# A change to a kernel

A Trainium2 kernel in raw Bass. Each change is traced through the code before it is run; then its result is given, and at the end why.

## The inputs

From the reference program:

~~~python
kernel_name = 'mk_conv_attn_hybrid_d2_conv_nchw512_r2_e1adaa'
~~~

The reference program's inputs, by name, type and shape:

~~~text
x: float32 [4, 256, 32, 32]
L0_conv_wk: float32 [128, 256]
L0_conv_bk: float32 [128]
L0_conv_wv: float32 [128, 256]
L0_conv_bv: float32 [128]
L0_conv_wq: float32 [128, 256]
L0_conv_bq: float32 [128]
L0_conv_wwg: float32 [128, 128]
L0_conv_bn1_g: float32 [128]
L0_conv_bn1_b: float32 [128]
L0_conv_bn1_m: float32 [128]
L0_conv_bn1_v: float32 [128]
L0_conv_wout: float32 [256, 128]
L0_conv_bout: float32 [256]
L0_conv_bn2_g: float32 [256]
L0_conv_bn2_b: float32 [256]
L0_conv_bn2_m: float32 [256]
L0_conv_bn2_v: float32 [256]
L1_attn_w_qkv: float32 [256, 768]
L1_attn_w_out: float32 [256, 256]
L1_attn_b_out: float32 [256]
L1_ffn_Wr: float32 [256, 8]
L1_ffn_W1: float32 [8, 256, 1024]
L1_ffn_b1: float32 [8, 1024]
L1_ffn_W2: float32 [8, 1024, 256]
L1_ffn_b2: float32 [8, 256]
~~~

## The kernel

This version passes the check below. Parts that the changes do not touch are left out, as marked.

~~~python
from contextlib import ExitStack
import concourse.bass as bass
from concourse import mybir
F32 = mybir.dt.float32
F16 = mybir.dt.float16
I32 = mybir.dt.int32
ALU = mybir.AluOpType
ACT = mybir.ActivationFunctionType
X_AXIS = mybir.AxisListType.X
P = 128
B, C, N = 4, 256, 1024
CC = C // P
NT = N // P
HALF = 512
# ... lines 15 to 18 left out
QK_ROWS = 3 * D
# ... lines 20 to 23 left out
assert (PAIRS - 1) % 6 == 0 and 2 * PAIRS + SINGLES >= (2 * B * N) // P + E - 1 and SINGLES > E and PAIRS % 2
TILES = PAIRS + SINGLES
WHOLE = B * 8 - 2
EARLY_MAX = (2 * (B - 1) * N - E * (TT - 1)) // TT
REGION = B * N + TT
# ... lines 29 to 34 stand in the diff
EPS = 1e-5
LOAD_GROUP = 16 * 7
LOAD_MAX = 16 * 2
QN = 256
UNITS = GROUPS * N // QN
# ... lines 40 to 60 left out
FREE = 1
PLACES = ("tk_made st_res1 pv_made fT_made st_v st_res0 rT_kept_v "
          "hs_kept st_out0 st_out1 st_out2 st_out3 f_kept qhi_kept qlo_kept vt_kept_a vt_kept_v idx_kept "
          "nrm_kept sum_kept y_kept f_out st_q0 st_q1 y_made y_out late_on")
# ... lines 65 to 73 left out
def pairs_through(n):
    return sum(not direct(m) for m in range(n + 1))
def rows_loaded(t):
    wide = sum(m < PAIRS for m in range(t % 2, t + 1, 2))
# ... lines 78 to 82 left out
def hybrid_block(nc, x, wk, bk, wv, bv, wq, bq, wwg, bn1_g, bn1_b, bn1_m, bn1_v, wout, bout,
# ... lines 84 to 89 left out
    q_hi_d, q_lo_d = scratch("q_hi_d", (B * C, N), F16), scratch("q_lo_d", (B * C, N), F16)
    k_hi_d, k_lo_d = scratch("k_hi_d", (B * C, N), F16), scratch("k_lo_d", (B * C, N), F16)
    v_d = scratch("v_d", (B * N, C), F32)
    res0_d = scratch("res0_d", (B * N, C), F32)
    res1_d = scratch("res1_d", (B * N + DUMP, C), F32)
    list_d = scratch("list_d", (E * REGION + TT, 3), I32)
    rows_d = scratch("rows_d", (B * N, ROW), F16)
    inv_d = scratch("inv_d", (2, GH, QN), F32)
    late_d = scratch("late_d", (P, LATE * WE), F16)
    with ctx:
        def sb(name, shape, dt):
            return ctx.enter_context(nc.sbuf_tensor(name, shape, dt))
        WB = sb("WB", [P, E, WE], F16)
        WORK = sb("WORK", [P, 17664], F32)
        PP = [ctx.enter_context(nc.psum_tensor(f"PP{i}", [P, 2 * HALF], F32)) for i in range(4)]
        identf = sb("identf", [P, P], F32)
        ident16 = sb("ident16", [P, P], F16)
        below16 = sb("below16", [P, P], F16)
        ones16 = sb("ones16", [P, P], F16)
# ... lines 109 to 116 left out
        vec = sb("vec", [P, 32], F32)
# ... lines 118 to 120 left out
        nmax = sb("nmax", [P, NT], F32)
        rsum = sb("rsum", [P, NT], F32)
        rinv = sb("rinv", [P, NT], F32)
        mxp = sb("mxp", [P, 2, 2, GH, 2], F32)
        mx = sb("mx", [P, 2 * GH], F32)
        nmr = sb("nmr", [2 * GH, P], F16)
# ... lines 127 to 135 left out
        held16 = sb("held16", [P, E], F16)
        chosen = sb("chosen", [P, E], F32)[:, :]
        pick16 = sb("pick16", [P, NT, E], F16)
# ... lines 139 to 143 left out
        def take(n):
            o[0] += n
            assert o[0] <= 17664
            return word_view(o[0] - n, n)
        X0 = take(2048).rearrange("p (c n) -> p c n", c=CC)
        QV = take(2048)
        qc, vc = [QV[:, i * N:(i + 1) * N].bitcast(F16).rearrange("p (s n) -> p s n", s=2) for i in range(2)]
        kT = take(1024)
        PA = take(3072)
# ... lines 153 to 158 stand in the diff
        y1 = PA[:, 0:N]
        lnT = PA[:, 0:2048].bitcast(F16).rearrange("p (c s n) -> p c s n", c=CC, s=2)
        wqkv_raw = PA[:, 0:1536].rearrange("p (c n) -> p c n", c=CC)
        tok = take(2048).rearrange("p (t c) -> p t c", t=NT)
        VT = tok
# ... lines 164 to 171 stand in the diff
        kwT = take(256).rearrange("p (c n) -> p c n", c=CC)
        woT = take(256).rearrange("p (c n) -> p c n", c=CC)
        kb = take(128)
        bob = take(256)
        wq_raw, wv_raw, wk_raw = tok[:, 0, :], tok[:, 1, :], tok[:, 2, :]
# ... lines 177 to 182 left out
        fill = QS[:, 0:3 * (E * REGION // P)].bitcast(I32).rearrange("p (j n) -> p j n", n=3)
        o[0] = 0
        stacked = "p (h n) -> p h n"
        QP = take(4096).bitcast(F16).rearrange("p (u h n) -> p u h n", u=2, h=GH)
        VV = [take(1024).rearrange("p (j d) -> p j d", j=NT)]
        KP = [None, take(2048).bitcast(F16).rearrange(stacked, h=GH)]
        OS = take(2048).rearrange("p (g n) -> p g n", g=GROUPS)
        t1 = take(2048).rearrange("p (t c) -> p t c", t=NT)
        VV.append(take(1024).rearrange("p (j d) -> p j d", j=NT))
        KP[0] = take(2048).bitcast(F16).rearrange(stacked, h=GH)
        wo_sb = take(CC * WIDE).rearrange("p (c n) -> p c n", c=CC)
        TABLE_AT = o[0] - CC * WIDE
        rows = word_view(17664 - NT * ROW // 2, NT * ROW // 2).bitcast(F16)\
            .rearrange("p (t s c) -> p t s c", t=NT, s=2)
        LATEW = WB[:, E - LATE:E, :].rearrange("p e n -> p (e n)")
        PR = [word[:, at:at + 8 * QN].rearrange("p (j h n) -> p j h n", j=2, h=GH) for word, at in
              ((WB[:, E - 3].bitcast(F32), 0), (WB[:, E - 3].bitcast(F32), 8 * QN), (WB[:, E - 2].bitcast(F32), 0))]
        PS = [WB[:, E - 2].bitcast(F32)[:, at:at + 4 * QN].rearrange("p (h n) -> p h n", h=GH)
              for at in (8 * QN, 12 * QN)]
        QM = WB[:, E - 1, 0:2 * N].rearrange("p (u n) -> p u n", u=2)
        KM = WB[:, E - 1, 2 * N:4 * N].rearrange("p (u n) -> p u n", u=2)
        AV = WB[:, E - 1, 4 * N:4 * N + 8 * QN].bitcast(F32).rearrange("p (u n) -> p u n", u=2)
        lnq = WB[:, E - 1, 4 * N + 8 * QN:WE].bitcast(F32).rearrange("p (t c) -> p t c", c=C)
        woTf = WB[:, E - 1, 4 * N:4 * N + 8 * P].bitcast(F32).rearrange("p (c i n) -> p c i n", c=CC, i=CC)
        o[0] = 0
        XS = [take(ROW) for _ in range(2)]
        xs = [a.bitcast(F16).rearrange("p (a s c) -> p a s c", a=2, s=2) for a in XS]
        xT = [take(512).bitcast(F16).rearrange("p (s n) -> p s n", s=4) for _ in range(2)]
        hid = take(2048).rearrange("p (k n) -> p k n", k=HC)
        split_f16 = "p (s k n) -> p s k n"
        hs = [take(2048).bitcast(F16).rearrange(split_f16, s=2, k=HC)]
        TB = take(1024)
        b2b = take(2048).rearrange("p (e c) -> p e c", e=E)
        take(2048)
        hs.append(take(2048).bitcast(F16).rearrange(split_f16, s=2, k=HC))
        ysb = [take(512).rearrange("p (a c) -> p a c", a=2) for _ in range(2)]
        assert o[0] <= TABLE_AT
        o[0] = TABLE_AT + CC * WIDE
        TC = take(752)
# ... lines 222 to 244 left out
        tf = [take(1024).rearrange("p (t c) -> p t c", t=4) for _ in range(2 * B)]
        ob = [take(1024).rearrange("p (c n) -> p c n", c=CC) for _ in range(4)]
        assert 17664 - NT * ROW // 2 >= PHASE_C
        SCORES = [PP[0][:, 0:HALF], PP[0][:, HALF:2 * HALF], PP[1][:, 0:HALF]]
        WEIGHED = PP[1][:, HALF:2 * HALF]
        TURNED = ((PP[1], (6, 7)), (PP[3], (3, 4, 5)), (PP[2], (0, 1, 2)))
        def turned_tokens(g):
            bank, of = TURNED[g]
            return bank[:, :].rearrange("p (c n) -> p c n", c=CC)[:, :, 0:len(of) * (P + E)]\
                .rearrange("p c (t n) -> p t c n", t=len(of)), slice(of[0], of[-1] + 1)
# ... lines 255 to 257 left out
        def slot_bank(before, k):
            odd = before % 2 if isinstance(before, int) else FIRST_SLOTS % 2
            return PP[2][:, (odd + k) % 2 * HALF:((odd + k) % 2 + 1) * HALF]
        def hidden_bank(k):
            return PP[k // 2 % 2][:, (k % 2) * HALF:(k % 2) * HALF + TT]
        def turned_bank(u):
            return PP[3][:, u * HALF:(u + 1) * HALF].bitcast(F16)
        S = {}
        def s(name):
# ... lines 267 to 273 stand in the diff
                     "vt_kept_a vt_kept_v res0_kept st_res0 st_v st_q0 st_q1 "
                     "ld_stage0 ld_stage1 split_hi split_lo st_last "
                     "ld_g0 ld_g1 ld_m0 ld_m1 sum_kept rstd_kept ld_nm mx_made mx_kept pair_kept ld_sum inv_kept st_inv ld_inv0 ld_inv1 st_made e_kept pv_made nrm_kept "
                     "c_made c_kept nm_kept nmr_kept ld_wo ld_res0 stat1_kept "
                     "sd1_kept ln1_kept hi_kept rows_kept rT_kept_v pick_kept "
# ... lines 279 to 285 left out
        BQ, BV, BK, G1, BB1, M1, V1, S1, BE1 = range(9)
# ... lines 287 to 289 left out
        def _(sp):
# ... lines 291 to 294 left out
            for dst, src in ((wq_raw, wq), (wv_raw, wv), (wk_raw, wk),
# ... lines 296 to 300 left out
                             (vec[:, BQ:BQ + 1], col(bq)), (vec[:, BV:BV + 1], col(bv)),
                             (vec[:, BK:BK + 1], col(bk)), (vec[:, G1:G1 + 1], col(bn1_g)),
                             (vec[:, BB1:BB1 + 1], col(bn1_b)), (vec[:, M1:M1 + 1], col(bn1_m)),
                             (vec[:, V1:V1 + 1], col(bn1_v)),
                             *((vec[:, at + c:at + c + 1], col(src[c * P:(c + 1) * P]))
                               for at, src in ((BO, bout), (G2, bn2_g), (BB2, bn2_b), (M2, bn2_m), (V2, bn2_v), (BA, b_out))
                               for c in range(CC))):
                sp.dma_start(dst, src).then_inc(s("ld_w"), 16)
# ... lines 309 to 319 left out
            def load_q(b, g, par):
                for r, src in enumerate((q_hi_d, q_hi_d, q_lo_d)):
                    part = src[bass.ds(b * C + g * P, P), :].rearrange("(h d) n -> d h n", d=D)
                    sp.dma_start(QP[r * D:(r + 1) * D, par], part).then_inc(s(f"ld_g{par}"), 16)
            def load_k(b, g, par):
                for r, src in enumerate((k_hi_d, k_lo_d, k_hi_d)):
                    part = src[bass.ds(b * C + g * P, P), :].rearrange("(h d) n -> d h n", d=D)
                    sp.dma_start(KP[par][r * D:(r + 1) * D], part).then_inc(s(f"ld_g{par}"), 16)
            def load_v(b, g, par):
                sp.dma_start(VV[par], v_d[bass.ds(b * N, N), g * P:(g + 1) * P]
# ... lines 330 to 335 left out
            def tokens(b, last):
# ... lines 337 to 342 left out
                if last:
                    sp.wait_ge(s("tk_made"), FREE + 3 * B)
                    for name, n in (("st_v", 16), ("st_q0", 64), ("st_q1", 64)):
# ... lines 346 to 349 left out
                sp.dma_start(res0_d[bass.ds(b * N, N), :].rearrange("(t p) c -> p t c", p=P), tok)\
# ... lines 351 to 363 left out
                sp.dma_start(v_d[bass.ds(b * N, N), :].rearrange("(t p) c -> p t c", p=P), VT)\
# ... lines 365 to 372 left out
            sp.wait_ge(s("st_q0"), FREE + 64 * B)
            sp.wait_ge(s("st_q1"), FREE + 64 * B)
# ... lines 375 to 381 left out
            def store_res1(tail, n):
                sp.wait_ge(s("stat1_kept"), n)
                sp.dma_start(res1_d[bass.ds(tail * N, N), :].rearrange("(t p) c -> p t c", p=P), t1)\
                  .then_inc(s("st_res1"), 16)
            def store_rows(tail, n):
                sp.wait_ge(s("rows_kept"), 4 * n)
                sp.dma_start(rows_d[tail * N:(tail + 1) * N, :].rearrange("(t p) n -> p t n", p=P),
# ... lines 389 to 399 left out
            def attend(b):
                first, last = b == 0, b == B - 1
                for k in range(UNITS):
# ... lines 403 to 436 left out
                    if k == 7:
# ... lines 438 to 441 left out
                        sp.dma_start(t1, res0_d[b * N:(b + 1) * N, :].rearrange("(t p) c -> p t c", p=P))\
# ... lines 443 to 483 left out
            for h in range(2 * B):
                sp.dma_start(tf[h], res1_d[h * HALF:(h + 1) * HALF, :].rearrange("(t p) c -> p t c", p=P))\
                  .then_inc(s(f"ld_f{h}"), 16)
            for h in range(2 * B):
                sp.wait_ge(s("f_out"), FREE + h + 1)
                sp.dma_start(ov[h // 2, :, :, (h % 2) * HALF:(h % 2 + 1) * HALF], ob[h % 4])\
# ... lines 490 to 493 left out
        def _(pool):
# ... lines 495 to 511 left out
            pool.sem_inc(s("pool_const"), 1)
# ... lines 513 to 526 left out
            per = E * REGION // P
            pool.iota(fill[:, :, 0], pattern=[[0, per]], base=0, channel_multiplier=0)
            pool.iota(fill[:, :, 1], pattern=[[1, per]], base=B * N, channel_multiplier=per - TT)
            pool.memset(fill[:, :, 2], 0)
            pool.drain()
# ... lines 532 to 538 stand in the diff
                pool.wait_ge(s("split_lo"), i + 1)
                if i + 2 < len(parts):
                    load_part(i + 2)
                if i == 4 * LATE - 1:
                    pool.dma_start(late_d[:, :], LATEW).then_inc(s("st_last"), 16)
            for name, n in (("st_v", 16), ("st_q0", 64), ("st_q1", 64), ("st_res0", 16)):
# ... lines 545 to 550 left out
            for k in range(B * N // TT):
# ... lines 552 to 567 left out
            def normalise(n):
                u = n % UNITS
                here = slice(u % 4 * QN, (u % 4 + 1) * QN)
                pool.wait_ge(s(f"ld_inv{n % 2}"), 16 * (n // 2 + 1))
                pool.tensor_tensor(OS[:, u // 4, here], AV[:, n % 2, 0:QN], AV[:, n % 2, QN:2 * QN], ALU.mult)\
                    .then_inc(s("nrm_kept"), 1)
            def tail_low(n, part):
                here, ring = slice(2 * part, 2 * part + 2), slice(2 * part % 4, 2 * part % 4 + 2)
                pool.wait_ge(s("hi_kept"), 4 * (n - 1) + part + 1)
                pool.tensor_tensor(rows[:, here, 1, :], lnq[:, ring], rows[:, here, 0, :], ALU.subtract)\
# ... lines 578 to 587 left out
            for n in range(B * STEPS):
# ... lines 589 to 593 left out
                if b and t in SCATTER_AT:
                    i = SCATTER_AT.index(t)
                    pool.wait_ge(s("pv_made"), FREE + n - 1)
                    scatter(b, range(2 * i, 2 * i + 2))
                if b and t - 1 in HIGH_AT:
                    tail_low(b, HIGH_AT.index(t - 1))
            def gather(t):
# ... lines 601 to 605 left out
                for a in range(2 if wide else 1):
                    pool.indirect_dma_start(
                        xs[t % 2][:, a].rearrange("p s c -> p (s c)"), None, rows_d[0:(B if t >= EARLY else B - 1) * N, :],
# ... lines 609 to 640 left out
        def _(act):
            act.wait_ge(s("dve_prep"), 1)
            act.activation(vec[:, 24:27], vec[:, 24:27], ACT.Sqrt).then_inc(s("act_prep"), 1)
            act.wait_ge(s("dve_prep"), 2)
            def keep_q(n):
                act.wait_ge(s("q_made"), n + 1)
                act.activation(qc[:, 0], PP[0][:, :], ACT.Identity, bias=vec[:, BQ:BQ + 1]).then_inc(s("q_kept"), 1)
            def keep_v(n):
                act.wait_ge(s("v_made"), n + 1)
                act.activation(vc[:, 0], PP[1][:, :], ACT.Identity, bias=vec[:, BV:BV + 1]).then_inc(s("v_kept"), 1)
            def split_weights(b, i):
                w = stage[:, i % 2, :]
                e = (b * 2 + (E - LATE + i // 4)) % E
                at = (i % 2) * HID + (0 if i % 4 < 2 else 2 * CC * HID)
                act.wait_ge(s(f"ld_stage{i % 2}"), 16 * (b * 4 + (i // 2 + 1)))
                hi = WB[:, bass.ds(e, 1), at:at + HID].rearrange("p o n -> p (o n)")
# ... lines 657 to 671 stand in the diff
                       .then_inc(s("x1_kept"), 1)
                act.wait_ge(s("st_v"), FREE + b * 16)
                for g in (1, 0, 2):
                    made, of = turned_tokens(g)
                    if g == 1:
                        act.wait_ge(s("tk_made"), FREE + b * 3 + 2)
                    else:
                        act.wait_ge(s("bst_kept"), b * 2 + (1 if g == 0 else 2))
                    act.activation(tok[:, of].rearrange("p t (c n) -> p t c n", c=CC), made[:, :, :, 0:P], ACT.Copy)
                    act.activation(lgp[:, :, of].rearrange("p c t e -> p t c e"), made[:, :, :, P:P + E], ACT.Copy)\
                       .then_inc(s("tk_kept_a"), 1)
                act.wait_ge(s("stat_kept"), b + 1)
                act.activation(small[:, 2], small[:, 1], ACT.Sqrt).then_inc(s("sd_kept"), 1)
# ... lines 685 to 691 stand in the diff
                for u in range(4):
                    act.wait_ge(s("qk_made"), b * 4 + (u + 1))
                    if u >= 2:
# ... lines 695 to 702 stand in the diff
                               scale=1.0 / WSCALE)\
                   .then_inc(s("vt_kept_a"), 1)
            keep_q(0)
            keep_v(0)
            for b in range(B):
# ... lines 708 to 711 left out
            def tail_norm(t, n):
# ... lines 713 to 716 left out
                op = act.activation(lnq[:, t % 4], t1[:, t], ACT.Identity,
                                    bias=small[:, 4, t:t + 1], scale=small[:, 3, t:t + 1])
                if t % 2:
                    op.then_inc(s("ln1_kept"), 1)
            def tail_high(part, n, src):
# ... lines 722 to 724 left out
                act.activation(rows[:, 2 * part:2 * part + 2, 0, :], src, ACT.Copy).then_inc(s("hi_kept"), 1)
            def keep_sums(n):
# ... lines 727 to 729 left out
                act.activation(AV[:, n % 2], WEIGHED, ACT.Copy).then_inc(s("sum_kept"), 1)
            def tail_gate(n):
                act.wait_ge(s("pick_kept"), n)
                act.activation(rs[:, 2], rs[:, 2], ACT.Exp).then_inc(s("gexp_kept"), 1)
            def attend(b):
                for t in range(STEPS):
# ... lines 736 to 738 left out
                    for c in range(4):
                        m = 4 * n + c
                        act.wait_ge(s("st_made"), m + 1)
                        act.activation(PR[n % 3][:, c // 2, c % 2 * 2:c % 2 * 2 + 2], SCORES[m % 3]
                                       .rearrange("p (h n) -> p h n", h=2), ACT.Exp).then_inc(s("e_kept"), 1)
# ... lines 744 to 749 left out
                    if t in NORM_AT:
                        tail_norm(NORM_AT.index(t), b)
                    if t in HIGH_AT:
                        part = HIGH_AT.index(t)
# ... lines 754 to 768 left out
            def norm_pair(part):
                for t in (2 * part, 2 * part + 1):
                    op = act.activation(t1[:, t], t1[:, t], ACT.Identity,
                                        bias=small[:, 4, t:t + 1], scale=small[:, 3, t:t + 1])
                op.then_inc(s("ln1_kept"), 1)
                tail_high(part, B, t1[:, 2 * part:2 * part + 2])
            def gelus(t):
                width = TT if t < PAIRS else P
                e = act.value_load(tile_e[0:1, t:t + 1], min_val=0, max_val=E - 1)
                for k in range(HC):
# ... lines 779 to 781 left out
                    act.activation(hid[:, k, 0:width], hidden_bank(k)[:, 0:width], ACT.Gelu,
                                   bias=b1c[:, bass.ds(e, 1), k], scale=1.0 / WSCALE)\
# ... lines 784 to 795 left out
            for h in range(2 * B):
# ... lines 797 to 799 left out
                act.activation(ob[u], PP[u][:, :].rearrange("p (c n) -> p c n", c=CC), ACT.Copy)\
                   .then_inc(s("f_out"), 1)
        @block.tensor
        def _(pe):
            def product(dst, pairs, sem_name=None):
                for n, (lhsT, rhs) in enumerate(pairs):
                    mm = pe.matmul(dst, lhsT, rhs, start=(n == 0), stop=(n == len(pairs) - 1))
                if sem_name:
                    mm.then_inc(s(sem_name), 1)
            pe.wait_ge(s("pool_const"), 1)
            pe.wait_ge(s("ld_w"), 16 * LOADS)
            for c in range(CC):
                cols = slice(c * P, (c + 1) * P)
# ... lines 813 to 816 left out
            pe.transpose(PP[0][:, 768:896], wwg_raw, identf[:, :]).then_inc(s("pe_prep"), 1)
            pe.wait_ge(s("dve_prep"), 1)
# ... lines 819 to 822 left out
            product(PP[1][:, 512:640], [(bkr, wwgT)], "pe_prep")
            pe.wait_ge(s("dve_prep"), 2)
            def halves(dst, w, src, sem_name):
                for h in range(2):
                    n = slice(h * HALF, (h + 1) * HALF)
                    product(dst[:, n], [(w(c), src[:, c, n]) for c in range(CC)],
                            sem_name if h else None)
            def project_half(n, dst, w, c):
                for h in range(2):
                    here = slice(h * HALF, (h + 1) * HALF)
                    mm = pe.matmul(dst[:, here], w[:, c], XB[n][:, c, here], start=(c == 0), stop=(c == CC - 1))
                return mm
            def project_q(n, c):
# ... lines 836 to 840 left out
                mm = project_half(n, PP[0], wqT, c)
                if c == CC - 1:
                    mm.then_inc(s("q_made"), 1)
            def project_v(n):
                if n:
                    pe.wait_ge(s("tk_kept_a"), 3 * n - 1)
                for c in range(CC):
                    mm = project_half(n, PP[1], wvT, c)
                mm.then_inc(s("v_made"), 1)
            def project_k(n):
                if n:
                    pe.wait_ge(s("tk_kept_a"), 3 * n)
                for t in range(NT):
                    at = slice(t * P, (t + 1) * P)
                    product(PP[2][:, at], [(XB[n][:, c, at], kwT[:, c]) for c in range(CC)],
                            "k_made" if t == NT - 1 else None)
            def tokens(b, last):
                def scores(i):
                    if i == 0:
                        pe.wait_ge(s("q_low"), b + 1)
                        pe.wait_ge(s("v_low"), b + 1)
# ... lines 862 to 866 left out
                    elif i >= 3:
                        pe.wait_ge(s("exp_kept"), b * NT + (i - 2))
                    for h in range(2):
                        product(PP[i % 3][:, h * HALF:(h + 1) * HALF],
                                [(vc[:, sv, i * P:(i + 1) * P], qc[:, sq, h * HALF:(h + 1) * HALF])
# ... lines 872 to 885 stand in the diff
                for i in range(NT):
                    if i + 3 < NT:
                        scores(i + 3)
                    weigh(i)
                for c in range(CC):
                    for h in range(2):
                        pe.wait_ge(s("y1_kept"), b * 2 + (h + 1))
                        product(PP[c][:, h * HALF:(h + 1) * HALF], [(woT[:, c], y1[:, h * HALF:(h + 1) * HALF])],
# ... lines 894 to 896 left out
                for c in range(CC):
                    pe.wait_ge(s("x1_kept"), b * 2 + (c + 1))
                    for g in (0, 1, 2) if c else (2, 1, 0):
# ... lines 900 to 902 left out
                        for i, t in enumerate(TURNED[g][1]):
                            mm = pe.matmul(made[:, i, c], XB[b][:, c, t * P:(t + 1) * P], idw[:, c],
                                           start=True, stop=True)
                        if c == CC - 1:
                            mm.then_inc(s("tk_made"), 1)
                if not last:
# ... lines 909 to 911 left out
                    pe.wait_ge(s("q_low"), b + 2)
                    pe.wait_ge(s("v_low"), b + 2)
                for c in range(CC):
                    for t in range(NT):
                        pe.wait_ge(s("ln_kept"), b * NT + (t + 1)) if c == 0 else None
                        mm = pe.transpose(PP[c][:, t * P:(t + 1) * P], ln[:, t, c * P:(c + 1) * P], identf[:, :])
                    mm.then_inc(s("lnT_made"), 1)
# ... lines 919 to 921 left out
                for u in range(4):
                    for w, d in ((0, 0), (1, 0), (0, 1)):
                        if u == 0 and d:
                            pe.wait_ge(s("lnT_kept_v"), b * 2 + 2)
                        for c in range(CC):
                            for h in range(2):
                                here = slice(h * HALF, (h + 1) * HALF)
                                mm = pe.matmul(PP[(u + 2) % 4][:, here], wqkv16[:, w, c, u * P:(u + 1) * P],
                                               lnT[:, c, d, here], start=(w + d + c == 0),
                                               stop=(d == 1 and c == CC - 1))
                    mm.then_inc(s("qk_made"), 1)
# ... lines 933 to 957 left out
            def max_group(n, b, before):
# ... lines 959 to 965 left out
                for h in range(GH):
                    rows_at = slice(h * D, (h + 1) * D)
                    mm = pe.matmul(PP[2 + h // 2][:, h % 2 * HALF:(h % 2 + 1) * HALF], QM[rows_at, g, at:at + P],
                                   KM[rows_at, g, k * HALF:(k + 1) * HALF], start=True, stop=True)
                mm.then_inc(s("mx_made"), 1)
# ... lines 971 to 975 left out
            def tail_project(t, b, before, n):
# ... lines 977 to 981 left out
                tok_at = slice(t * P, (t + 1) * P)
                product(bank[:, 0:WIDE], [(OS[:, k, tok_at], wo_sb[:, k]) for k in range(CC)], "c_made")
            def tail_ranks(b, before, n):
# ... lines 985 to 991 left out
                for t in range(NT):
                    mm = pe.matmul(bank[:, t * E:(t + 1) * E], ones16[:, :], held16[:, :],
                                   start=False, stop=(t == NT - 1))
                mm.then_inc(s("c_made"), 1)
# ... lines 996 to 1009 left out
            def sum_heads(n):
                into = lambda h: WEIGHED[h * D:(h + 1) * D, QN:2 * QN]
                if direct(n):
                    for i in range(2):
                        for h in range(GH):
                            mm = pe.matmul(into(h), onesf[:, :], PR[n % 3][:, i, h], start=False,
                                           stop=(n % 4 == 3 and i == 1), skip_group_check=True)
                else:
                    pe.wait_ge(s("pair_kept"), pairs_through(n))
                    for h in range(GH):
                        mm = pe.matmul(into(h), onesf[:, :], PS[n % 2][:, h], start=False,
                                       stop=(n % 4 == 3), skip_group_check=True)
                mm.then_inc(s("pv_made"), 1)
            def score_chunk(n, c):
# ... lines 1024 to 1027 left out
                for i in range(2):
                    h = c % 2 * 2 + i
                    mm = pe.matmul(SCORES[m % 3][:, i * QN:(i + 1) * QN], KP[g][0:QK_ROWS + 1, h, j * P:(j + 1) * P],
                                   QP[0:QK_ROWS + 1, g, h, q:q + QN], start=(i == 0), stop=True,
                                   skip_group_check=True)
                mm.then_inc(s("st_made"), 1)
            def attend(b):
# ... lines 1035 to 1037 left out
                for t in range(STEPS):
# ... lines 1039 to 1057 left out
                    if not first:
                        if t in PROJECT_AT:
                            tail_project(PROJECT_AT.index(t), b, before, b)
# ... lines 1061 to 1070 left out
            for c in range(CC):
                for i in range(CC):
                    mm = pe.transpose(PP[1][:, (2 * c + i) * P:(2 * c + i + 1) * P],
                                      wo_sb[:, i, c * P:(c + 1) * P], identf[:, :])
            mm.then_inc(s("wT_made"), 1)
            pe.wait_ge(s("wT_kept"), 1)
            for i in range(CC):
                product(PP[1][:, HALF + i * E:HALF + (i + 1) * E], [(woTf[:, c, i], wrc[:, c]) for c in range(CC)],
# ... lines 1079 to 1093 left out
            def turn(t, u, n_load, wide=True):
# ... lines 1095 to 1097 left out
                for q in range(4):
                    for a in range(2 if wide else 1):
                        at = q * TT + a * P
                        mm = pe.transpose(turned_bank(u)[:, at:at + P],
                                          xs[u][:, a, q // 2, (q % 2) * P:(q % 2 + 1) * P], ident16[:, :])
                mm.then_inc(s("xT_made"), 1)
# ... lines 1104 to 1119 left out
            def second(t, u, e, wide=True, after=None):
# ... lines 1121 to 1123 left out
                for a in halves:
                    pairs = [(hs[u][:, d, k, a * P:(a + 1) * P], weights(e, 2 * CC * HID + (w * HC + k) * C, C))
                             for w, d in MEET for k in range(HC)]
                    for n, (lhsT, rhs) in enumerate(pairs):
                        mm = pe.matmul(PP[2][:, u * HALF + a * C:u * HALF + (a + 1) * C], lhsT, rhs,
                                       start=(n == 0), stop=(n == len(pairs) - 1))
                        if after is not None and a == 0 and n == 15:
                            later = expert(slice(after, after + 1))
                mm.then_inc(s("y_made"), 1)
# ... lines 1133 to 1135 left out
            e_past, e_now = None, expert(slice(0, 1))
            for t in range(TILES + 1):
# ... lines 1138 to 1145 left out
                if t == 1:
                    pe.wait_ge(s("idx_kept"), FREE + B)
                    product(PP[2][:, HALF:HALF + E], [(ones16[:, :], held16[:, :])], "cnt_made")
# ... lines 1149 to 1155 left out
                elif t + 1 < TILES:
                    e_next = expert(slice(1, 2))
                e_past, e_now = e_now, e_next
            for h in range(2 * B):
# ... lines 1160 to 1163 left out
                for c in range(CC):
                    for t in range(4):
                        mm = pe.transpose(PP[u][:, c * HALF + t * P:c * HALF + (t + 1) * P],
                                          tf[h][:, t, c * P:(c + 1) * P], identf[:, :])
                mm.then_inc(s("fT_made"), 1)
        @block.vector
        def _(dve):
# ... lines 1171 to 1174 left out
            dve.wait_ge(s("ld_w"), 16 * LOADS)
            dve.memset(ones_all, 1.0).then_inc(s("ones_kept"), 1)
            dve.wait_ge(s("pe_prep"), 1)
# ... lines 1178 to 1182 left out
            dve.tensor_scalar(bkr, identf[:, :], 0.0, vec[:, BK:BK + 1], ALU.mult, ALU.add)
            dve.tensor_scalar(vec[:, 24:25], vec[:, V1:V1 + 1], EPS, None, ALU.add)
            dve.tensor_scalar(vec[:, 25:27], vec[:, V2:V2 + 2], EPS, None, ALU.add)
            dve.memset(held16[:, :], 0.0)
            dve.drain()
            dve.sem_inc(s("dve_prep"), 1)
            dve.wait_ge(s("act_prep"), 1)
            dve.reciprocal(vec[:, 27:30], vec[:, 24:27])
            dve.drain()
            dve.tensor_tensor(vec[:, S1:S1 + 1], vec[:, 27:28], vec[:, G1:G1 + 1], ALU.mult)
            dve.tensor_tensor(vec[:, S2:S2 + 2], vec[:, 28:30], vec[:, G2:G2 + 2], ALU.mult)
            dve.tensor_tensor(vec[:, BO:BO + 2], vec[:, BO:BO + 2], vec[:, M2:M2 + 2], ALU.subtract)
            dve.drain()
            dve.tensor_tensor(vec[:, M1:M1 + 1], vec[:, M1:M1 + 1], vec[:, S1:S1 + 1], ALU.mult)
            dve.tensor_tensor(vec[:, BO:BO + 2], vec[:, BO:BO + 2], vec[:, S2:S2 + 2], ALU.mult)
# ... lines 1198 to 1203 stand in the diff
            dve.tensor_scalar(wmean[:, :], PP[1][:, 640:640 + E], -1.0 / C, None, ALU.mult)
            dve.drain()
            dve.sem_inc(s("dve_prep"), 1)
            dve.tensor_copy(idw[:, :, 0:P], identf[:, :].unsqueeze(1).broadcast_to((P, CC, P)))
            dve.tensor_tensor(idw[:, :, P:P + E], wr_raw, wmean[:, :].unsqueeze(1).broadcast_to((P, CC, E)), ALU.add)
            dve.tensor_tensor(wrc[:, :, :], wr_raw, wmean[:, :].unsqueeze(1).broadcast_to((P, CC, E)), ALU.add)
            dve.drain()
            for c in range(CC):
                op = dve.tensor_scalar(wr_bob[:, c], wrc[:, c], vec[:, BA + c:BA + c + 1], None, ALU.mult)
# ... lines 1213 to 1215 left out
            dve.scalar_tensor_tensor(out=wqkv16[:, 1], in0=wqkv_raw, scalar=WSCALE, in1=wqkv16[:, 0],
                                     op0=ALU.mult, op1=ALU.subtract)
# ... lines 1218 to 1230 left out
            def low_halves(n):
                for made, to, at, name in ((PP[0], qc, BQ, "q"), (PP[1], vc, BV, "v")):
                    dve.wait_ge(s(f"{name}_kept"), n + 1)
                    dve.scalar_tensor_tensor(out=to[:, 1], in0=made[:, :], scalar=vec[:, at:at + 1], in1=to[:, 0],
                                             op0=ALU.add, op1=ALU.subtract).then_inc(s(f"{name}_low"), 1)
            def keep_k(n):
                low_halves(n)
                dve.wait_ge(s("k_made"), n + 1)
                dve.tensor_tensor(kT.rearrange("p (t o) -> p t o", t=NT), PP[2][:, :]
                                  .rearrange("p (t o) -> p t o", t=NT),
                                  kb.unsqueeze(1).broadcast_to((P, NT, P)), ALU.add).then_inc(s("k_kept"), 1)
# ... lines 1242 to 1253 stand in the diff
                       .then_inc(s("max_kept"), 1)
                    if i:
                        scale_keys(i - 1)
                scale_keys(NT - 1)
                dve.wait_ge(s("av_made"), b * NT + NT)
                for h in range(2):
                    n = slice(h * HALF, (h + 1) * HALF)
                    dve.tensor_scalar(y1[:, n], PP[3][:, n], vec[:, S1:S1 + 1], vec[:, BE1:BE1 + 1],
                                      ALU.mult, ALU.add).then_inc(s("y1_kept"), 1)
                for c in range(CC):
                    dve.wait_ge(s("cv_made"), b * 2 + (c + 1))
                    dve.scalar_tensor_tensor(out=XB[b][:, c], in0=PP[c][:, :], scalar=vec[:, S2 + c:S2 + c + 1],
                                             in1=XB[b][:, c], op0=ALU.mult, op1=ALU.add).then_inc(s("cv_kept"), 1)
                for g in (0, 2, 1):
# ... lines 1268 to 1272 left out
                    for i, t in enumerate(TURNED[g][1]):
                        op = dve.bn_stats(bst[:, t], made[:, i, :, 0:P])
                    if g != 1:
                        op.then_inc(s("bst_kept"), 1)
# ... lines 1277 to 1281 left out
                dve.wait_ge(s("st_q0"), FREE + b * 64)
                dve.wait_ge(s("st_q1"), FREE + b * 64)
                dve.wait_ge(s("tk_kept_a"), 3 * b + 3)
                for t in range(NT):
                    dve.tensor_scalar(ln[:, t], tok[:, t], mv[:, t, 0:1], small[:, 3, t:t + 1],
                                      ALU.subtract, ALU.mult).then_inc(s("ln_kept"), 1)
# ... lines 1288 to 1292 left out
                for c in range(CC):
                    dve.wait_ge(s("lnT_kept_a"), b * 2 + (c + 1))
                    dve.tensor_tensor(lnT[:, c, 1], PP[c][:, :], lnT[:, c, 0], ALU.subtract)\
# ... lines 1296 to 1299 left out
                for u in range(4):
                    dve.wait_ge(s("qhi_kept"), FREE + b * 4 + (u + 1))
                    dve.scalar_tensor_tensor(out=qs[:, u % 2, 1], in0=PP[(u + 2) % 4][:, :],
                                             scalar=(C ** -0.5 if u < 2 else 1.0) / WSCALE, in1=qs[:, u % 2, 0],
                                             op0=ALU.mult, op1=ALU.subtract).then_inc(s("qlo_kept"), 1)
# ... lines 1305 to 1321 left out
            def reduce_group(n, b):
                _, _, k = group_place(n)
# ... lines 1324 to 1353 left out
            def tail_pick(part, n):
# ... lines 1355 to 1371 left out
                elif part == 3:
                    dve.tensor_tensor(val, val, per_expert(w8[:, :], NT), ALU.mult)
                    dve.tensor_tensor(rs[:, 2], rs[:, 1], rs[:, 0], ALU.subtract)
# ... lines 1375 to 1402 left out
            def tail_gates(tail, n):
                here = slice(tail * NT, (tail + 1) * NT)
# ... lines 1405 to 1451 left out
            def finish_unit(n):
                u = n % UNITS
                here = slice(u % 4 * QN, (u % 4 + 1) * QN)
# ... lines 1455 to 1519 left out
            def split_hidden(t, u, wide=True):
                width = TT if wide else P
                for j in range(HC // 2):
# ... lines 1523 to 1526 left out
                    dve.tensor_tensor(hs[u][:, 1, k, 0:width], hid[:, k, 0:width], hs[u][:, 0, k, 0:width],
                                      ALU.subtract).then_inc(s("hs_kept"), 1)
# ... lines 1529 to 1666 left out
            def tail_low(part):
                here = slice(2 * part, 2 * part + 2)
# ... lines 1669 to 1687 left out
            for t in range(TILES):
# ... lines 1689 to 1696 left out
                if t == 0:
                    dve.wait_ge(s("cnt_made"), 1)
                    dve.tensor_copy(cnt3, PP[2][:, HALF:HALF + E]).then_inc(s("cnt_kept"), 1)
# ... lines 1700 to 1732 left out
~~~

## The check

Each version is built for the chip and then run in the instruction-level simulator with its race detector on. The run must end, and the outputs must be finite and agree with the reference within bounds. A version can fail by a data race, a semaphore race, a deadlock, NaN or inf, wrong values, a read of memory that it has not written, or a refusal by the build. The simulator fills memory that was never written with NaN and refuses most reads of bytes that still belong to an earlier tile. The race detector takes semaphore waits and drains, with what follows from them, as order. Queue order serves between TensorE's matmuls and transposes, except in the row-tile case below; on another engine it does not order a compute instruction's write after an earlier compute instruction's read, whatever the distance. It also counts as data races, when nothing orders them, two engines on one PSUM bank and 32-partition quadrant, reads included; two matmuls from different row tiles of one tiling mode into one bank and quadrant; and two Pool instructions in which different Q7 cores both read or both write the same 16 partitions, the cores being counted from each operand's start partition. A wait on an engine's compute instruction covers its earlier compute instructions. Most reads of SBUF or PSUM bytes last written under another tensor's name are refused, padding included.

## Change 1, to the kernel above

~~~diff
--- before.py
+++ after.py
@@ -29,6 +29,8 @@
 TABLE = TILES
 LOADS = 28
 WSCALE = 64.0
+KSCALE = 256.0
+REST_BY_VECTOR = (3, 7)
 MSCALE = 64.0
 WE = 8192
 BIG = 3.0e38
@@ -153,6 +155,8 @@
         prob = [PA[:, i * N:(i + 1) * N] for i in range(3)]
         SPARE = WB[:, E - LATE - 1].bitcast(F32)
         prob.append(SPARE[:, 2 * N:3 * N])
+        halved = "p (s n) -> p s n"
+        prob = [a.bitcast(F16).rearrange(halved, s=2) for a in prob]
         planes = "p (c n) -> p c n"
         XB = [X0, SPARE[:, 0:2 * N].rearrange(planes, c=CC), X0,
               WB[:, E - LATE].bitcast(F32)[:, 0:2 * N].rearrange(planes, c=CC)]
@@ -164,8 +168,10 @@
         QS = take(2048)
         ln = QS.rearrange("p (t c) -> p t c", t=NT)
         qs = QS.bitcast(F16).rearrange("p (u s n) -> p u s n", u=2, s=2)
+        expo = [QS[:, i * N:(i + 1) * N] for i in range(2)]
         stage = take(2048).rearrange("p (u n) -> p u n", u=2)
-        kTs = [take(P) for _ in range(3)] + [SPARE[:, 3 * N:3 * N + P]]
+        kTs = [a.bitcast(F16).rearrange(halved, s=2)
+               for a in [take(P) for _ in range(3)] + [SPARE[:, 3 * N:3 * N + P]]]
         wqkv16 = take(1536).bitcast(F16).rearrange("p (s c n) -> p s c n", s=2, c=CC)
         wqT = take(256).rearrange("p (c n) -> p c n", c=CC)
         wvT = take(256).rearrange("p (c n) -> p c n", c=CC)
@@ -267,7 +273,7 @@
             if name not in S:
                 S[name] = sem(name)
             return S[name]
-        for name in ("q_low v_low ld_w ld_x0 ld_x1 ld_y0 ld_y1 bst_kept pool_const pe_prep dve_prep act_prep "
+        for name in ("q_low v_low ld_w ld_x0 ld_x1 ld_y0 ld_y1 bst_kept hi_on lo_pool lo_dve pool_const pe_prep dve_prep act_prep "
                      "q_made v_made k_made q_kept v_kept k_kept sc_made max_kept exp_kept ks_kept "
                      "av_made y1_kept cv_made cv_kept x1_kept tk_made tk_kept_a stat_kept "
                      "sd_kept ln_kept lnT_made lnT_kept_a lnT_kept_v qk_made qhi_kept qlo_kept vt_made "
@@ -532,7 +538,15 @@
             pool.dma_start(list_d[0:E * REGION, :].rearrange("(p j) n -> p j n", p=P), fill).then_inc(s("st_zero"), 16)
             pool.dma_start(list_d[E * REGION:, :].rearrange("(o j) n -> o j n", o=1), fill[0:1, 0:TT])\
                 .then_inc(s("st_zero"), 16)
+            def low_exponentials(b, i):
+                pool.wait_ge(s("hi_on"), b * NT + i + 1)
+                if i >= 4:
+                    pool.wait_ge(s("av_made"), b * NT + (i - 3))
+                pool.tensor_tensor(prob[i % 4][:, 1], expo[i % 2], prob[i % 4][:, 0], ALU.subtract)\
+                    .then_inc(s("lo_pool"), 1)
             for i, (e, _, at, gap) in enumerate(parts):
+                for k in {0: (0, 1, 2), 1: (4, 5, 6)}.get(i % 8, ()):
+                    low_exponentials(i // 8, k)
                 hi, lo = WB[:, e, at:at + HID], WB[:, e, at + gap:at + gap + HID]
                 pool.wait_ge(s("split_hi"), i + 1)
                 pool.tensor_tensor(lo, stage[:, i % 2, :], hi, ALU.subtract).then_inc(s("split_lo"), 1)
@@ -657,15 +671,26 @@
                 act.activation(hi, w, ACT.Copy, scale=WSCALE)
                 act.activation(w, w, ACT.Copy, scale=WSCALE).then_inc(s("split_hi"), 1)
             def tokens(b, last):
+                def rests(n):
+                    late = sum(i <= n for i in REST_BY_VECTOR)
+                    act.wait_ge(s("lo_pool"), b * (NT - 2) + n + 1 - late)
+                    if late or b:
+                        act.wait_ge(s("lo_dve"), b * 2 + late)
+                if b:
+                    act.wait_ge(s("st_q0"), FREE + b * 64)
+                    act.wait_ge(s("st_q1"), FREE + b * 64)
                 for i in range(NT):
                     act.wait_ge(s("max_kept"), b * NT + (i + 1))
+                    if i >= 2:
+                        rests(i - 2)
+                    act.activation(expo[i % 2], PP[i % 3][:, :], ACT.Exp, bias=nmax[:, i:i + 1],
+                                   accum_out=rsum[:, i:i + 1]).then_inc(s("exp_kept"), 1)
                     if i >= 4:
                         act.wait_ge(s("av_made"), b * NT + (i - 3))
-                    act.activation(prob[i % 4], PP[i % 3][:, :], ACT.Exp, bias=nmax[:, i:i + 1],
-                                   accum_out=rsum[:, i:i + 1]).then_inc(s("exp_kept"), 1)
-                    if i % 2 == 0:
-                        split_weights(b, i // 2)
-                split_weights(b, 4)
+                    act.activation(prob[i % 4][:, 0], expo[i % 2], ACT.Copy).then_inc(s("hi_on"), 1)
+                    if i == 2:
+                        split_weights(b, 0)
+                split_weights(b, 1)
                 for c in range(CC):
                     act.wait_ge(s("cv_kept"), b * 2 + (c + 1))
                     act.activation(XB[b][:, c], XB[b][:, c], ACT.Relu, bias=vec[:, BE2 + c:BE2 + c + 1])\
@@ -685,7 +710,8 @@
                 if not last:
                     keep_q(b + 1)
                     keep_v(b + 1)
-                split_weights(b, 5)
+                split_weights(b, 2)
+                split_weights(b, 3)
                 for c in range(CC):
                     act.wait_ge(s("lnT_made"), b * 2 + (c + 1))
                     act.activation(lnT[:, c, 0], PP[c][:, :], ACT.Copy).then_inc(s("lnT_kept_a"), 1)
@@ -695,8 +721,7 @@
                         act.wait_ge(s(f"st_q{u % 2}"), FREE + b * 64 + 32)
                     act.activation(qs[:, u % 2, 0], PP[(u + 2) % 4][:, :], ACT.Copy,
                                    scale=(C ** -0.5 if u < 2 else 1.0) / WSCALE).then_inc(s("qhi_kept"), 1)
-                    if u < 2:
-                        split_weights(b, 6 + u)
+                    split_weights(b, 4 + u)
                 act.wait_ge(s("vt_made"), b * 2 + 1)
                 act.wait_ge(s("st_res0"), FREE + b * 16 + 16)
                 act.activation(VT[:, 0:4], PP[2][:, :].rearrange("p (t c) -> p t c", t=4), ACT.Copy,
@@ -872,14 +897,19 @@
                                  for sv, sq in ((0, 0), (0, 1), (1, 0))],
                                 "sc_made" if h else None)
                 def weigh(i):
-                    pe.wait_ge(s("exp_kept"), b * NT + (i + 1))
+                    pe.wait_ge(s("hi_on"), b * NT + (i + 1))
                     pe.wait_ge(s("ks_kept"), b * NT + (i + 1))
+                    if i in REST_BY_VECTOR:
+                        pe.wait_ge(s("lo_dve"), b * 2 + REST_BY_VECTOR.index(i) + 1)
+                    else:
+                        pe.wait_ge(s("lo_pool"), b * (NT - 2) + i + 1 - (i > 3))
                     if i == 0:
                         pe.wait_ge(s("vt_kept_v"), FREE + b)
                     for h in range(2):
-                        mm = pe.matmul(PP[3][:, h * HALF:(h + 1) * HALF], kTs[i % 4],
-                                       prob[i % 4][:, h * HALF:(h + 1) * HALF],
-                                       start=(i == 0), stop=(i == NT - 1))
+                        here = slice(h * HALF, (h + 1) * HALF)
+                        for n, (sk, sp) in enumerate(((0, 0), (0, 1), (1, 0))):
+                            mm = pe.matmul(PP[3][:, here], kTs[i % 4][:, sk], prob[i % 4][:, sp, here],
+                                           start=(i + n == 0), stop=(i == NT - 1 and n == 2))
                     mm.then_inc(s("av_made"), 1)
                 for i in range(3):
                     scores(i)
@@ -1198,6 +1228,7 @@
             dve.drain()
             dve.tensor_tensor(vec[:, BE1:BE1 + 1], vec[:, BB1:BB1 + 1], vec[:, M1:M1 + 1], ALU.subtract)
             dve.tensor_tensor(vec[:, BE2:BE2 + 2], vec[:, BO:BO + 2], vec[:, BB2:BB2 + 2], ALU.add)
+            dve.tensor_scalar(vec[:, S1:S1 + 1], vec[:, S1:S1 + 1], 1.0 / KSCALE, None, ALU.mult)
             dve.wait_ge(s("pe_prep"), 2)
             dve.tensor_copy(kwT, PP[1][:, 0:256].rearrange("p (c n) -> p c n", c=CC))
             dve.tensor_copy(kb, PP[1][:, 512:640])
@@ -1242,12 +1273,22 @@
             def tokens(b, last):
                 def scale_keys(i):
                     dve.wait_ge(s("exp_kept"), b * NT + (i + 1))
+                    dve.tensor_scalar(rsum[:, i:i + 1], rsum[:, i:i + 1], 1.0 / KSCALE, None, ALU.mult)
+                    dve.drain()
                     dve.reciprocal(rinv[:, i:i + 1], rsum[:, i:i + 1])
                     dve.drain()
                     if i >= 4:
                         dve.wait_ge(s("av_made"), b * NT + (i - 3))
-                    dve.tensor_scalar(kTs[i % 4], kT[:, i * P:(i + 1) * P], rinv[:, i:i + 1], None,
-                                      ALU.mult).then_inc(s("ks_kept"), 1)
+                    key = kT[:, i * P:(i + 1) * P]
+                    dve.tensor_scalar(kTs[i % 4][:, 0], key, rinv[:, i:i + 1], None, ALU.mult)
+                    dve.drain()
+                    dve.scalar_tensor_tensor(out=kTs[i % 4][:, 1], in0=key, scalar=rinv[:, i:i + 1],
+                                             in1=kTs[i % 4][:, 0], op0=ALU.mult, op1=ALU.subtract)\
+                       .then_inc(s("ks_kept"), 1)
+                    if i in REST_BY_VECTOR:
+                        dve.wait_ge(s("hi_on"), b * NT + i + 1)
+                        dve.tensor_tensor(prob[i % 4][:, 1], expo[i % 2], prob[i % 4][:, 0], ALU.subtract)\
+                           .then_inc(s("lo_dve"), 1)
                 for i in range(NT):
                     dve.wait_ge(s("sc_made"), b * NT + (i + 1))
                     dve.tensor_reduce(nmax[:, i:i + 1], PP[i % 3][:, :], X_AXIS, ALU.max, negate=True)\
~~~

### Trace

1. The hunks, in order.
   - Constants: `KSCALE` and `REST_BY_VECTOR = (3, 7)` are added.
   - `prob`: the four slots become fp16 planes, `s=2`, of 1024 elements each.
   - `expo`: two fp32 slots of 1024 words in `QS`. `kTs` becomes two fp16 planes of 128.
   - Semaphores: `hi_on`, `lo_pool`, `lo_dve` are added.
   - Pool: `low_exponentials` runs ahead of parts 0 and 1 of each eight.
   - ACT: Exp goes to `expo`, Copy goes to the high plane, `rests` is added, and `split_weights` calls move.
   - PE: `weigh` issues three fp16 products per half into `PP[3]`.
   - DVE: `S1` is divided by 256, key halves are split, and two low planes are made.

2. Shapes and operands. `prob` has 1024 words, hence 2048 fp16, hence two planes of 1024. A `kTs` slot has 128 words, hence two planes of 128. PE takes fp16 on both sides, 512 columns per half, which fits one 2 KiB bank. Pool operands are `expo` and `prob`, all in SBUF, so the rule that GpSimd cannot reach PSUM holds. No SBUF is added, because every view reuses an existing span. This closes.

3. Accumulation. `start=(i + n == 0)` is true only at i=0, n=0 per half, and `stop` only at i=7, n=2. The halves are columns 0:512 and 512:1024, two separate banks, so neither start clears the other's bits. It closes.

4. Scale. `rsum` becomes sum/256, `rinv` 256/sum, the keys 256 times larger, and `S1` is divided by 256. M1's product with `S1` is formed before a `dve.drain()` that precedes the new division, so `BE1` uses the undivided `S1`. The later `dve.drain()` before `dve_prep` orders the division ahead of its use in `y1`. Exp values are at most 1, and fp16 high plus remainder is finer than fp16 alone. No fault in values.

5. Counts for deadlock, batch 0.
   - ACT i=2 calls `rests(0)`: `lo_pool >= 1`. Pool's k=0 waits `hi_on >= 1`, which ACT has given at i=0.
   - ACT i=4 needs `lo_pool >= 3` (k=2, from `hi_on >= 3`) and `av_made >= 1`. PE's `weigh(0)` needs `lo_pool >= 1` and `ks_kept >= 1`.
   - ACT i=5, `rests(3)`: late=1, `lo_pool >= 3`, `lo_dve >= 1`. DVE makes that in `scale_keys(3)` after `hi_on >= 4`.
   - ACT i=6, `rests(4)`: `lo_pool >= 4`. Pool's k=4 precedes part 1, after part 0, whose `split_hi` comes from `split_weights(b, 0)` after i=2.
   - ACT i=7 needs `lo_pool >= 5`, from k=5.
   - `weigh(6)` needs 6+1-1 = 6; `weigh(7)` needs `lo_dve >= 2`.

   For b=3, `weigh(0)` needs 3*6+1 = 19, Pool's first in that batch. Eight parts per batch match the calls 0, 1, 2, 3 and 4+u. No cycle appears.

6. Slot reuse. At i=2, Exp rewrites `expo[0]`. Its readers were ACT's Copy and Pool's subtract at i=0. `lo_pool >= 1` covers Pool, and Pool had waited `hi_on >= 1`, which covers the Copy. At i=5 DVE's read of slot 1 is covered by `lo_dve >= 1`. The `prob` slots at i>=4 wait `av_made >= i-3`, the first being `weigh(0)`. Reuse inside a batch is sound.

7. Is the write by Exp ordered before the read by the next ACT instruction? At i=0 the lines are `act.activation(expo[i % 2], ... ).then_inc(s("exp_kept"), 1)` and then `act.activation(prob[i % 4][:, 0], expo[i % 2], ACT.Copy)`. For i<4 nothing stands between them. For i>=4 `av_made >= i-3` names an earlier product and says nothing about this Exp. ACT never waits on `exp_kept`, and there is no drain. DVE's new pair is different: `kTs[i % 4][:, 0]` is followed by `dve.drain()` before its reader. The Trainium skill's VectorE page reports that a same-engine read after write without a semaphore can be stale, and names a ScalarE accumulator output used as the next `scale` as one case. Issue order on ACT is thus not completion, and semaphores and drains are what the detector takes as order. Exp and Copy share all 1024 words of the slot, in every trip.

8. Does anything else use `QS` before the first Exp? `fill = QS[:, 0:3 * (E * REGION // P)]`. `b2b` gives E=8 (2048/256), and `hid` with WE=8192 gives TT=256, so REGION is 4352 and `fill` is 3*272 = 816 words. `expo[0]` is words 0 to 1023 of the same span. Pool writes `fill` by iota and memset after its `pool.sem_inc(s("pool_const"), 1)`, and two DMAs then read it, incrementing `st_zero`.

9. What holds ACT's first Exp behind those DMAs? The new waits on `st_q0` and `st_q1` stand under `if b:`, so batch 0 skips them. `max_kept >= 1` leads back through `sc_made`, `q_low`, `q_kept` and `q_made` to loads and `pool_const`, which precedes the fill. No printed wait of that path names `st_zero` or anything Pool does after the fill. Formerly `QS` was first written by DVE's `ln`, behind `tk_kept_a >= 3` and several weight splits, so the change moves the first write much earlier. Lines 708 to 711 and the load waits are left out, so an unseen wait could close this one; the printed lines do not.

10. Remaining places. The in-place `rsum` scaling is drained before the reciprocal. `split_weights` later in the batch still waits `ld_stage`, and Pool's part loop consumes in the same sequence. At b>=1 the `st_q` waits cover SP's reads of `qs` before Exp rewrites `QS`. At the batch's end DVE's `ln` stands behind `av_made` 8, which covers the `expo` readers. These close.

11. Weighing. Counts, shapes and values hold, so deadlock and wrong values are unlikely. Two unordered overlaps remain. The Copy reads `expo` straight after Exp on the same ACT queue, with no wait or drain that covers that Exp, on every trip and every schedule. In batch 0 the first `expo[0]` write also overlaps the 816-word `fill` and its DMAs, with no printed wait. Both would be reported as unordered accesses to SBUF, so the forecast is a data race early in batch 0. The doubt is whether the detector accepts ACT queue order for a read after a write, together with an unseen wait for the fill.

Verdict before the run: it fails with a data race (chance of passing: 15 in 100).

### Result

The version failed with a data race.

~~~text
RaceCondition: Single-core race (core 0)
READ(WORK) without proper synchronization with prior op WRITE(WORK) which is Activation instruction #4, but this READ is only synchronized with Activation instructions through #3.
Prior Instruction I-2841 : ACT Activation wait:S[max_kept]>=1 out=[dt.float32@WORK_set+10240:[[17664, 128], [1, 1024]], dt.float32@rsum_set:[[8, 128], [1, 1]]] in=[dt.float32@PP0_set:[[1024, 128], [1, 1024]], dt.float32@nmax_set:[[8, 128], [1, 1]], 1, 0] func=ActivationFunctionType.Exp  update:S[exp_kept]++1
Current Instruction I-2842 : ACT Activation out=[dt.float16@WORK_set+10240:[[35328, 128], [1, 1024]]] in=[dt.float32@WORK_set+10240:[[17664, 128], [1, 1024]], 0, 1, 0] func=ActivationFunctionType.Copy  update:S[hi_on]++1
~~~

## Trying a fix

Step 7 found this. I-2841 is the first Exp, writing `expo[0]` at `WORK` word 10240; I-2842 is the Copy reading it, covered only through Activation #3 of 4. The repair must make ACT wait on that Exp's own `exp_kept` count.

~~~diff
--- before.py
+++ after.py
@@ -688,4 +688,5 @@
                     if i >= 4:
                         act.wait_ge(s("av_made"), b * NT + (i - 3))
+                    act.wait_ge(s("exp_kept"), b * NT + (i + 1))
                     act.activation(prob[i % 4][:, 0], expo[i % 2], ACT.Copy).then_inc(s("hi_on"), 1)
                     if i == 2:
~~~

Each Exp raises `exp_kept` by one, so `b * NT + (i + 1)` names the Exp just issued, in every trip, and cannot deadlock. The remaining doubt is the `fill` overlap of steps 8 and 9: an unprinted wait likely orders it, since the message passed over the first Exp's own write. If none does, a second data race on `WORK` will show. Chance of passing: 66 in 100.

The patched version passed the check.

The pass confirms that the `exp_kept` wait removes the reported race and that no second race hid behind it; the patched version was not run on a chip. The patch cures the fault: the awaited count is that of the Exp whose output the Copy reads. It gives up only the overlap of those two. The try's "must" is too strict: a drain on ACT between the two, or a wait on work that itself waited for that Exp, would order them as well. The forecast's unprinted wait for `fill` is a guess; the pass does not show which line orders it.

## Why change 1 failed

The deciding rule is the check's: waits and drains, with what follows from them, are order, and ScalarE's queue order did not order this read after the write. Before the change Exp wrote `prob[i % 4]` directly and PE read it behind `exp_kept`, so no ScalarE instruction read Exp's 1024 words.

Harm on a chip is unclear. The Trainium skill's VectorE page measured stale same-engine reads, including a ScalarE accumulator used as the next `scale`, but the case here is a 1024-element Copy behind its writer.

The trace in hindsight. The forecast was right. Step 7 decided it.

Step 11 is false on its second overlap: "Both would be reported as unordered accesses to SBUF". The patched version adds only the `exp_kept` wait, so `fill` and `expo[0]` still share 816 words, and the check accepted it. Step 9's doubt is thereby settled in the simulator, though the printed lines do not show what orders the two.

Step 9's "Formerly `QS` was first written by DVE's `ln`" is also false: Pool's `fill` writes that span, as step 8 itself says. The passing run also bears out step 5's finding of no deadlock and the scale of step 4.

To carry over. When a change makes an instruction read what an earlier one on the same ScalarE or VectorE queue wrote, look between them for a drain, a wait on the semaphore of the writer or of a later compute instruction of its engine, or a wait on work that itself waited for the writer. A wait on work that neither waited for the writer nor is a later compute instruction of its engine does not supply the order.
